# First version of a hand-synchronised one-layer LM tower (token embedding, decay scan, ternary feed-forward) on five engines with a rolled loop

A Trainium2 kernel in raw Bass, reviewed for correctness before it was run.

## The reference

~~~python
import numpy as np
import jax
import jax.numpy as jnp
def _softmax(x, axis=-1):
    return jax.nn.softmax(x, axis=axis)
def _gelu(x):
    return jax.nn.gelu(x, approximate=True)
def _silu(x):
    return jax.nn.silu(x)
def _sigmoid(x):
    return jax.nn.sigmoid(x)
def _layernorm(x, axis=-1, eps=1e-05):
    m = jnp.mean(x, axis=axis, keepdims=True)
    v = jnp.var(x, axis=axis, keepdims=True)
    return (x - m) / jnp.sqrt(v + eps)
def _scatter_add(tgt, idx, src, axis=0):
    return tgt.at[idx].add(src)
def _segment_sum(src, seg, n):
    return jax.ops.segment_sum(src, seg, n)
kernel_name = 'mk_lm_tower_d1_tok_ids1024_r4_20980b'
def setup_inputs(seed: int=0):
    np.random.seed(seed)
    _w = jnp.asarray
    def _rec_inputs():
        import jax
        import jax.numpy as jnp
        _rk = jax.random.key(seed)
        x = jax.random.randint(jax.random.fold_in(_rk, 1), (8, 2048), 0, 12564, jnp.int32)
        return x
    x = _rec_inputs()
    def _L0_tok_setup():
        import jax, jax.numpy as jnp
        import numpy as np
        VOCAB = 50257
        NUM_DIM = 256
        BATCH = 4
        SEQ = 1024
        key = jax.random.key(seed)
        k_tok, k_w, k_b = jax.random.split(key, 3)
        tokens = jax.random.randint(k_tok, (BATCH, SEQ), 0, VOCAB)
        weight = jax.random.normal(k_w, (NUM_DIM, VOCAB), dtype=jnp.float32) * 0.02
        bias = jax.random.normal(k_b, (NUM_DIM,), dtype=jnp.float32) * 0.02
        return {'tokens': tokens, 'weight': weight, 'bias': bias}
    _L0_tok_all = _L0_tok_setup()
    _L0_tok_in = {k: v for k, v in _L0_tok_all.items() if k in ('weight', 'bias')}
    del _L0_tok_all
    def _L0_attn_setup():
        import jax, jax.numpy as jnp
        import numpy as np
        D = 256
        N = 64
        EPS = 1e-06
        key = jax.random.key(seed)
        ks = jax.random.split(key, 10)
        sD = 1.0 / np.sqrt(D)
        sN = 1.0 / np.sqrt(N)
        x = jax.random.normal(ks[0], (8, 1024, D), dtype=jnp.float32)
        A_log = jax.random.normal(ks[1], (N,), dtype=jnp.float32)
        WB = jax.random.uniform(ks[2], (N, D), jnp.float32, -sD, sD)
        bB = jax.random.uniform(ks[3], (N,), jnp.float32, -sD, sD)
        WC = jax.random.uniform(ks[4], (N, D), jnp.float32, -sD, sD)
        bC = jax.random.uniform(ks[5], (N,), jnp.float32, -sD, sD)
        Wd = jax.random.uniform(ks[6], (1, D), jnp.float32, -sD, sD)
        bd = jax.random.uniform(ks[7], (1,), jnp.float32, -sD, sD)
        Wo = jax.random.uniform(ks[8], (D, N), jnp.float32, -sN, sN)
        bo = jax.random.uniform(ks[9], (D,), jnp.float32, -sN, sN)
        return {'x': x, 'A_log': A_log, 'WB': WB, 'bB': bB, 'WC': WC, 'bC': bC, 'Wd': Wd, 'bd': bd, 'Wo': Wo, 'bo': bo}
    _L0_attn_all = _L0_attn_setup()
    _L0_attn_in = {k: v for k, v in _L0_attn_all.items() if k in ('A_log', 'WB', 'bB', 'WC', 'bC', 'Wd', 'bd', 'Wo', 'bo')}
    del _L0_attn_all
    def _L0_ffn_setup():
        import jax, jax.numpy as jnp
        import numpy as np
        LN_EPS = 1e-05
        def layer_norm(x, g, b):
            mu = jnp.mean(x, axis=-1, keepdims=True)
            var = jnp.mean(jnp.square(x - mu), axis=-1, keepdims=True)
            return (x - mu) * jax.lax.rsqrt(var + LN_EPS) * g + b
        def ternary_quant(w):
            scale = 1.0 / jnp.clip(jnp.mean(jnp.abs(w)), 1e-05)
            wq = jnp.clip(jnp.round(w * scale), -1.0, 1.0) / scale
            return w + jax.lax.stop_gradient(wq - w)
        key = jax.random.key(seed)
        ks = jax.random.split(key, 3)
        dim, hidden = (256, 1024)
        B, S = (8, 256)
        x = jax.random.normal(ks[0], (B, S, dim), dtype=jnp.float32)
        w1 = jax.random.normal(ks[1], (hidden, dim), dtype=jnp.float32) * 0.02
        w2 = jax.random.normal(ks[2], (dim, hidden), dtype=jnp.float32) * 0.02
        return {'x': x, 'ln1_g': jnp.ones((dim,), jnp.float32), 'ln1_b': jnp.zeros((dim,), jnp.float32), 'w1': w1, 'b1': jnp.zeros((hidden,), jnp.float32), 'ln2_g': jnp.ones((hidden,), jnp.float32), 'ln2_b': jnp.zeros((hidden,), jnp.float32), 'w2': w2, 'b2': jnp.zeros((dim,), jnp.float32)}
    _L0_ffn_all = _L0_ffn_setup()
    _L0_ffn_in = {k: v for k, v in _L0_ffn_all.items() if k in ('ln1_g', 'ln1_b', 'w1', 'b1', 'ln2_g', 'ln2_b', 'w2', 'b2')}
    del _L0_ffn_all
    return {'x': x, 'L0_tok_weight': _L0_tok_in['weight'], 'L0_tok_bias': _L0_tok_in['bias'], 'L0_attn_A_log': _L0_attn_in['A_log'], 'L0_attn_WB': _L0_attn_in['WB'], 'L0_attn_bB': _L0_attn_in['bB'], 'L0_attn_WC': _L0_attn_in['WC'], 'L0_attn_bC': _L0_attn_in['bC'], 'L0_attn_Wd': _L0_attn_in['Wd'], 'L0_attn_bd': _L0_attn_in['bd'], 'L0_attn_Wo': _L0_attn_in['Wo'], 'L0_attn_bo': _L0_attn_in['bo'], 'L0_ffn_ln1_g': _L0_ffn_in['ln1_g'], 'L0_ffn_ln1_b': _L0_ffn_in['ln1_b'], 'L0_ffn_w1': _L0_ffn_in['w1'], 'L0_ffn_b1': _L0_ffn_in['b1'], 'L0_ffn_ln2_g': _L0_ffn_in['ln2_g'], 'L0_ffn_ln2_b': _L0_ffn_in['ln2_b'], 'L0_ffn_w2': _L0_ffn_in['w2'], 'L0_ffn_b2': _L0_ffn_in['b2']}
def reference(x, L0_tok_weight, L0_tok_bias, L0_attn_A_log, L0_attn_WB, L0_attn_bB, L0_attn_WC, L0_attn_bC, L0_attn_Wd, L0_attn_bd, L0_attn_Wo, L0_attn_bo, L0_ffn_ln1_g, L0_ffn_ln1_b, L0_ffn_w1, L0_ffn_b1, L0_ffn_ln2_g, L0_ffn_ln2_b, L0_ffn_w2, L0_ffn_b2):
    import jax
    import jax.numpy as jnp
    def _L0_tok_ref(tokens, weight, bias):
        import jax, jax.numpy as jnp
        import numpy as np
        VOCAB = 50257
        NUM_DIM = 256
        BATCH = 4
        SEQ = 1024
        table = weight.T
        return jnp.take(table, tokens, axis=0) + bias
    def _L0_attn_ref(x, A_log, WB, bB, WC, bC, Wd, bd, Wo, bo):
        import jax, jax.numpy as jnp
        import numpy as np
        D = 256
        N = 64
        EPS = 1e-06
        A = -jax.nn.softplus(A_log)
        B_t = jnp.einsum('bld,nd->bln', x, WB) + bB
        _C_proj = jnp.einsum('bld,nd->bln', x, WC) + bC
        Delta = jax.nn.softplus(jnp.einsum('bld,nd->bln', x, Wd) + bd)
        dA = jnp.exp(A * Delta)
        dB = (dA - 1.0) / (A + EPS) * B_t
        conv = jnp.cumprod(dA, axis=1)
        ones = jnp.ones_like(dA[:, :1, :])
        Ct = jnp.concatenate([ones, conv[:, :-1, :]], axis=1)
        z = dB / (Ct + EPS)
        s = jnp.cumsum(z, axis=1)
        X_state = Ct * s
        Y = jnp.einsum('bln,dn->bld', Ct * X_state, Wo) + bo
        return Y
    def _L0_ffn_ref(x, ln1_g, ln1_b, w1, b1, ln2_g, ln2_b, w2, b2):
        import jax, jax.numpy as jnp
        import numpy as np
        LN_EPS = 1e-05
        def layer_norm(x, g, b):
            mu = jnp.mean(x, axis=-1, keepdims=True)
            var = jnp.mean(jnp.square(x - mu), axis=-1, keepdims=True)
            return (x - mu) * jax.lax.rsqrt(var + LN_EPS) * g + b
        def ternary_quant(w):
            scale = 1.0 / jnp.clip(jnp.mean(jnp.abs(w)), 1e-05)
            wq = jnp.clip(jnp.round(w * scale), -1.0, 1.0) / scale
            return w + jax.lax.stop_gradient(wq - w)
        h = layer_norm(x, ln1_g, ln1_b)
        h = jnp.einsum('bsd,hd->bsh', h, ternary_quant(w1)) + b1
        h = jax.nn.gelu(h, approximate=False)
        h = layer_norm(h, ln2_g, ln2_b)
        out = jnp.einsum('bsh,dh->bsd', h, ternary_quant(w2)) + b2
        return out
    h = _L0_tok_ref(x, L0_tok_weight, L0_tok_bias)
    h = h + _L0_attn_ref(_layernorm(h, axis=-1), L0_attn_A_log, L0_attn_WB, L0_attn_bB, L0_attn_WC, L0_attn_bC, L0_attn_Wd, L0_attn_bd, L0_attn_Wo, L0_attn_bo)
    h = h + _L0_ffn_ref(_layernorm(h, axis=-1), L0_ffn_ln1_g, L0_ffn_ln1_b, L0_ffn_w1, L0_ffn_b1, L0_ffn_ln2_g, L0_ffn_ln2_b, L0_ffn_w2, L0_ffn_b2)
    return h
_drawn_inputs = setup_inputs
def setup_inputs(seed=0):
    import zlib
    import numpy as np
    out = dict(_drawn_inputs(seed))
    spreads = {'L0_ffn_ln1_g': (1.0, 0.2),
     'L0_ffn_ln1_b': (0.0, 0.1),
     'L0_ffn_b1': (0.0, 0.1),
     'L0_ffn_ln2_g': (1.0, 0.2),
     'L0_ffn_ln2_b': (0.0, 0.1),
     'L0_ffn_b2': (0.0, 0.1)}
    factors = {'L0_attn_bB': 8.0}
    for name, (base, spread) in spreads.items():
        noise = np.random.default_rng([zlib.crc32(name.encode()), seed]).standard_normal(out[name].shape)
        drawn = base * np.exp(spread * noise) if base else spread * noise
        out[name] = jnp.asarray(drawn.astype(out[name].dtype))
    for name, factor in factors.items():
        out[name] = (out[name] * factor).astype(out[name].dtype)
    return out
~~~

## The kernel

A first version; none has passed the check yet.

The kernel runs the whole tower as a software pipeline over 16 units, each holding 512 positions of two batch rows, with the middle units in a runtime loop on every engine. The recurrence is computed as exponentials of a running sum of Delta, with a Newton-corrected reciprocal, and the two batch rows are stacked on the partitions. The feed-forward uses exact ternary fp16 weights against hi/lo fp16 splits of the activations. The second layer norm is folded in after the product, using extra weight columns for the mean and a ones-matmul for the squares. Monotonic semaphores, waited on with values computed from the unit number, order everything.

~~~python
from contextlib import ExitStack
import concourse.bass as bass
from concourse import mybir
ALU = mybir.AluOpType
ACT = mybir.ActivationFunctionType
AX = mybir.AxisListType
F32 = mybir.dt.float32
F16 = mybir.dt.float16
I32 = mybir.dt.int32
P = 128
D = 256
KD = D // P
N = 64
HID = 1024
KH = HID // P
BATCH, SEQ = 8, 2048
TG = 512
TILES = TG // P
UT = 2 * TILES
CHUNKS = SEQ // TG
PAIRS = BATCH // 2
UNITS = PAIRS * CHUNKS
WO = D + 2
TINY = 7
LN_EPS = 1e-5
EPS = 1e-6
XS = 16.0
US = 32.0
class Unit:
    def __init__(self, pair, k):
        self.n = pair * CHUNKS + k
        self.slot = k % CHUNKS
        self.pair = pair + k // CHUNKS
def zero(x):
    return isinstance(x, int) and x == 0
def schedule(eng, stage):
    stage(0, 0, 9)
    with eng.Fori(0, PAIRS - 1) as pair:
        for k in range(1, CHUNKS + 1):
            stage(pair, k, 9)
    for k in range(1, CHUNKS):
        stage(PAIRS - 1, k, CHUNKS - 1 - k)
def lm_tower(nc, tokens, table, tok_bias, a_log, b_bias, d_bias, proj_w, wo_t, bo, ln1_g, ln1_b, w1_t, b1, ln2_g,
             ln2_b, w2_t, b2, out):
    with ExitStack() as ctx:
        def sb(name, shape, dt=F32):
            return ctx.enter_context(nc.sbuf_tensor(name, shape, dt))
        def ps(name):
            return ctx.enter_context(nc.psum_tensor(name, [P, TG], F32))
        def sem(name):
            return ctx.enter_context(nc.semaphore(name))
        ident = sb("ident", [P, P])
        ones = sb("ones", [P, P])
        ones_row = sb("ones_row", [P, TG])
        eps_col = sb("eps_col", [P, 1])
        half = sb("half", [P, UT])
        tok_bias_b = sb("tok_bias_b", [P, D])
        bo_b = sb("bo_b", [P, D])
        b2_b = sb("b2_b", [P, D])
        end_bias_b = sb("end_bias_b", [P, D])
        colsum_b = sb("colsum_b", [P, D])
        proj = sb("proj", [P, KD, 4 * N])
        wo2 = sb("wo2", [P, D])
        t1 = sb("t1", [P, KD, HID], F16)
        t2 = sb("t2", [P, KH, WO], F16)
        absum = sb("absum", [P, 2])
        wscale = sb("wscale", [P, 2])
        winv = sb("winv", [P, 2])
        gelu_scale = sb("gelu_scale", [P, 1])
        alpha_scale = sb("alpha_scale", [P, 1])
        a_col = sb("a_col", [P, 1])
        a_soft = sb("a_soft", [P, 1])
        a_neg = sb("a_neg", [P, 1])
        a_inv = sb("a_inv", [P, 1])
        bb_col = sb("bb_col", [P, 1])
        bd_col = sb("bd_col", [P, 1])
        g1_col = sb("g1_col", [P, KD])
        g1_s = sb("g1_s", [P, KD])
        b1n_col = sb("b1n_col", [P, KD])
        b1_col = sb("b1_col", [P, KH])
        b1_eff = sb("b1_eff", [P, KH])
        g2_col = sb("g2_col", [P, KH])
        b2n_col = sb("b2n_col", [P, KH])
        g2_zero = sb("g2_zero", [P, KH])
        g2_some = sb("g2_some", [P, KH])
        g2_safe = sb("g2_safe", [P, KH])
        g2_s = sb("g2_s", [P, KH])
        g2_inv = sb("g2_inv", [P, KH])
        idx = sb("idx", [P, CHUNKS, UT], I32)
        E = sb("E", [P, CHUNKS, UT, D])
        st1 = sb("st1", [P, UT, 6])
        mv1 = sb("mv1", [P, UT, 2])
        rs1 = sb("rs1", [P, UT])
        xn = sb("xn", [P, UT, D])
        xnT = sb("xnT", [P, KD, 2, TG])
        xb = sb("xb", [P, TG])
        xa = sb("xa", [P, TG])
        delta = sb("delta", [P, TG])
        dsum = sb("dsum", [P, 2, TG + 1])
        dA = sb("dA", [P, TG])
        ct = sb("ct", [P, TG])
        ct2 = sb("ct2", [P, TG])
        lc = sb("lc", [P, TG])
        r0 = sb("r0", [P, TG])
        er = sb("er", [P, TG])
        rn = sb("rn", [P, TG])
        zz = sb("zz", [P, TG])
        ssum = sb("ssum", [P, 2, TG])
        G = sb("G", [P, TG])
        st2 = sb("st2", [P, UT, 6])
        mv2 = sb("mv2", [P, UT, 2])
        rs2 = sb("rs2", [P, UT])
        xn2 = sb("xn2", [P, UT, D])
        x_hi = sb("x_hi", [P, 2, KD, TG], F16)
        x_lo = sb("x_lo", [P, 2, KD, TG], F16)
        gf = sb("gf", [P, KH, TG])
        sq = sb("sq", [P, KH, TG])
        sq4 = sb("sq4", [P, KH // 2, TG])
        sq1 = sb("sq1", [P, TG])
        u_hi = sb("u_hi", [P, 2, KH, TG], F16)
        u_lo = sb("u_lo", [P, 2, KH, TG], F16)
        po = sb("po", [P, TILES, WO])
        s_sum = sb("s_sum", [P, TILES])
        s_mean = sb("s_mean", [P, TILES])
        s_msq = sb("s_msq", [P, TILES])
        s_var = sb("s_var", [P, TILES])
        s_rs = sb("s_rs", [P, TILES])
        s_alpha = sb("s_alpha", [P, TILES])
        s_beta = sb("s_beta", [P, TILES])
        fin = sb("fin", [P, 2, D])
        w1_f, w2_f = [u_lo[:, g, :, :].rearrange("p a b -> p (a b)").bitcast(F32).rearrange("p (k n) -> p k n", k=k)
                      for g, k in ((0, KD), (1, KH))]
        scratch = gf[:, 0:4, :].rearrange("p a b -> p (a b)")
        wide = sq[:, 0:2, :].rearrange("p a b -> p (a b)").rearrange("p (k n) -> p k n", k=KH)
        wide2 = sq[:, 2:4, :].rearrange("p a b -> p (a b)").rearrange("p (k n) -> p k n", k=KH)
        T = [ps("T0"), ps("T1")]
        H = [ps("H0"), ps("H1")]
        O = [ps("O0"), ps("O1")]
        X = [ps("X0"), ps("X1")]
        SQ_PS = O[0][:, 300:300 + TILES]
        small_in = sem("small_in")
        w_in = sem("w_in")
        idx_in = [sem(f"idx_in{c}") for c in range(CHUNKS)]
        gathered = [sem(f"gathered{c}") for c in range(CHUNKS)]
        stored = [sem(f"stored{c}") for c in range(CHUNKS)]
        pool_const = sem("pool_const")
        prep_v = sem("prep_v")
        prep_a = sem("prep_a")
        abs_ps = sem("abs_ps")
        bias_ps = sem("bias_ps")
        h_ready = sem("h_ready")
        st1_done = sem("st1_done")
        mv1_done = sem("mv1_done")
        rs1_sum = sem("rs1_sum")
        rs1_done = sem("rs1_done")
        xn_done = sem("xn_done")
        bo_added = sem("bo_added")
        xt_ps = sem("xt_ps")
        xt_a = sem("xt_a")
        xt_v = sem("xt_v")
        proj_ps = sem("proj_ps")
        xb_done = sem("xb_done")
        xa_done = sem("xa_done")
        delta_done = sem("delta_done")
        carry_done = sem("carry_done")
        dsum_done = sem("dsum_done")
        dA_done = sem("dA_done")
        ct_done = sem("ct_done")
        lc_done = sem("lc_done")
        r0_done = sem("r0_done")
        ct2_done = sem("ct2_done")
        er_done = sem("er_done")
        rn_done = sem("rn_done")
        v_done = sem("v_done")
        z_done = sem("z_done")
        ssum_done = sem("ssum_done")
        g_done = sem("g_done")
        y_ps = sem("y_ps")
        h2_done = sem("h2_done")
        st2_done = sem("st2_done")
        mv2_done = sem("mv2_done")
        rs2_sum = sem("rs2_sum")
        rs2_done = sem("rs2_done")
        xn2_done = sem("xn2_done")
        end_added = sem("end_added")
        x2_ps = sem("x2_ps")
        x_hi_done = sem("x_hi_done")
        x_lo_done = sem("x_lo_done")
        hid_ps = sem("hid_ps")
        gelu_done = sem("gelu_done")
        sq_done = sem("sq_done")
        u_hi_done = sem("u_hi_done")
        u_done = sem("u_done")
        sq_sum = sem("sq_sum")
        o_ps = sem("o_ps")
        po_done = sem("po_done")
        sq_ps = sem("sq_ps")
        tiny = sem("tiny")
        s_rs_done = sem("s_rs_done")
        fin_q = sem("fin_q")
        out_done = sem("out_done")
        held_v, held_p = sem("held_v"), sem("held_p")
        small = [(a_col, a_log), (bb_col, b_bias), (bd_col, d_bias), (g1_col, ln1_g), (b1n_col, ln1_b),
                 (b1_col, b1), (g2_col, ln2_g), (b2n_col, ln2_b), (wo2, wo_t)]
        rows = [(tok_bias_b, tok_bias), (bo_b, bo), (b2_b, b2)]
        SMALL = 16 * (len(small) + len(rows) + 1)
        block = ctx.enter_context(nc.Block())
        @block.sync
        def _(sp):
            def load_idx(v):
                if not zero(v.pair):
                    sp.wait_ge(gathered[v.slot], v.pair * (16 * UT))
                sp.dma_start(idx[:, v.slot, :], tokens[bass.ds(v.pair * CHUNKS + v.slot, 1), :, :].rearrange(
                    "a p t -> (a p) t")).then_inc(idx_in[v.slot], 16)
            def store(v, g):
                sp.wait_ge(out_done, v.n * UT + (g + 1) * TILES)
                dst = out[bass.ds(v.pair * 2 + g, 1), v.slot * TG:(v.slot + 1) * TG, :].rearrange(
                    "a (t p) d -> p (a t) d", p=P)
                sp.dma_start(dst, E[:, v.slot, g * TILES:(g + 1) * TILES, :]).then_inc(stored[v.slot], 16)
            for c in range(CHUNKS - 1):
                load_idx(Unit(0, c))
            sp.dma_start(w1_f[:, :, :], w1_t.rearrange("(k p) n -> p k n", p=P)).then_inc(w_in, 16)
            sp.dma_start(w2_f[:, :, :], w2_t.rearrange("(k p) n -> p k n", p=P)).then_inc(w_in, 16)
            for dst, src in rows:
                sp.dma_start(dst[:, :], src.partition_broadcast(P)).then_inc(small_in, 16)
            for dst, src in small:
                sp.dma_start(dst[:, :], src).then_inc(small_in, 16)
            sp.dma_start(proj[:, :, :], proj_w.rearrange("(k p) n -> p k n", p=P)).then_inc(small_in, 16)
            def stage(pair, k, left):
                if left >= 3:
                    load_idx(Unit(pair, k + 3))
                if k or not zero(pair):
                    store(Unit(pair, k - 1), 1)
                store(Unit(pair, k), 0)
            schedule(sp, stage)
            store(Unit(PAIRS - 1, CHUNKS - 1), 1)
            for c in range(CHUNKS):
                sp.wait_ge(stored[c], 32 * PAIRS)
        @block.gpsimd
        def _(pool):
            nc.gpsimd.memset(ones[:, :], 1.0).then_inc(pool_const, 1)
            nc.gpsimd.memset(ones_row[:, :], 1.0).then_inc(pool_const, 1)
            nc.gpsimd.memset(half[:, :], -0.5).then_inc(pool_const, 1)
            pool.wait_ge(pool_const, 3)
            nc.gpsimd.affine_select(out=ident[:, :], in_=ones[:, :], pattern=[[-1, P]], compare_op=ALU.is_equal,
                                    fill=0.0, base=0, channel_multiplier=1).then_inc(pool_const, 1)
            def gather(v):
                pool.wait_ge(idx_in[v.slot], (v.pair + 1) * 16)
                if not zero(v.pair):
                    pool.wait_ge(stored[v.slot], v.pair * 32)
                pool.sem_inc(held_p, 1)
                for t in range(UT):
                    nc.gpsimd.indirect_dma_start(
                        out=E[:, v.slot, t, :], out_offset=None, in_=table,
                        in_offset=bass.IndirectOffsetOnAxis(ap=idx[:, v.slot, t:t + 1], axis=0),
                    ).then_inc(gathered[v.slot], 16)
            def add_row(v, row):
                return nc.gpsimd.tensor_tensor(E[:, v.slot, :, :], E[:, v.slot, :, :],
                                               row[:, :].unsqueeze(1).broadcast_to([P, UT, D]), ALU.add)
            def embed(v):
                pool.wait_ge(gathered[v.slot], (v.pair + 1) * (16 * UT))
                add_row(v, tok_bias_b).then_inc(h_ready, 1)
            def norm1(v):
                pool.wait_ge(mv1_done, v.n + 1)
                pool.sem_inc(held_p, 1)
                nc.gpsimd.tensor_scalar(rs1[:, :], mv1[:, :, 1], 1.0, LN_EPS, ALU.mult, ALU.add).then_inc(rs1_sum, 1)
                pool.wait_ge(rs1_sum, v.n + 1)
                nc.gpsimd.tensor_tensor(rs1[:, :], rs1[:, :], half[:, :], ALU.pow).then_inc(rs1_done, 1)
            def add_bo(v):
                pool.wait_ge(xn_done, v.n * 2 + 2)
                add_row(v, bo_b).then_inc(bo_added, 1)
            def norm2(v):
                pool.wait_ge(mv2_done, v.n + 1)
                pool.sem_inc(held_p, 1)
                nc.gpsimd.tensor_scalar(rs2[:, :], mv2[:, :, 1], 1.0 + LN_EPS, LN_EPS * LN_EPS, ALU.mult,
                                        ALU.add).then_inc(rs2_sum, 1)
                pool.wait_ge(rs2_sum, v.n + 1)
                nc.gpsimd.tensor_tensor(rs2[:, :], rs2[:, :], half[:, :], ALU.pow).then_inc(rs2_done, 1)
            def add_end(v):
                pool.wait_ge(xn2_done, v.n * 2 + 2)
                add_row(v, end_bias_b).then_inc(end_added, 1)
            def sum_squares(n):
                pool.wait_ge(sq_done, n * KH + KH)
                nc.gpsimd.tensor_tensor(sq4[:, :, :], sq[:, 0:4, :], sq[:, 4:8, :], ALU.add).then_inc(sq_sum, 1)
                pool.wait_ge(sq_sum, n * 3 + 1)
                nc.gpsimd.tensor_tensor(sq4[:, 0:2, :], sq4[:, 0:2, :], sq4[:, 2:4, :], ALU.add).then_inc(sq_sum, 1)
                pool.wait_ge(sq_sum, n * 3 + 2)
                if not zero(n):
                    pool.wait_ge(sq_ps, n)
                nc.gpsimd.tensor_tensor(sq1[:, :], sq4[:, 0, :], sq4[:, 1, :], ALU.add).then_inc(sq_sum, 1)
            def root_hidden(n):
                pool.wait_ge(tiny, n * TINY + 5)
                nc.gpsimd.tensor_tensor(s_rs[:, :], s_var[:, :], half[:, 0:TILES], ALU.pow).then_inc(s_rs_done, 1)
            for c in range(3):
                gather(Unit(0, c))
            pool.wait_ge(pool_const, 4)
            pool.wait_ge(small_in, SMALL)
            embed(Unit(0, 0))
            norm1(Unit(0, 0))
            add_bo(Unit(0, 0))
            embed(Unit(0, 1))
            norm2(Unit(0, 0))
            add_end(Unit(0, 0))
            norm1(Unit(0, 1))
            add_bo(Unit(0, 1))
            def stage(pair, k, left):
                n = Unit(pair, k).n
                if not zero(n):
                    root_hidden(n * 2 - 1)
                if left >= 2:
                    embed(Unit(pair, k + 2))
                sum_squares(n * 2)
                if left >= 3:
                    gather(Unit(pair, k + 3))
                if left >= 2:
                    norm1(Unit(pair, k + 2))
                root_hidden(n * 2)
                if left >= 1:
                    norm2(Unit(pair, k + 1))
                sum_squares(n * 2 + 1)
                if left >= 1:
                    add_end(Unit(pair, k + 1))
                if left >= 2:
                    add_bo(Unit(pair, k + 2))
            schedule(pool, stage)
            root_hidden(UNITS * 2 - 1)
        @block.scalar
        def _(act):
            def copy_xt(v):
                for h in range(2):
                    act.wait_ge(xt_ps, v.n * 2 + (h + 1))
                    if not zero(v.n):
                        act.wait_ge(proj_ps, v.n)
                    nc.scalar.copy(xnT[:, 0, h, :], T[0][:, :]).then_inc(xt_a, 1)
            def softplus_part(v):
                act.wait_ge(proj_ps, v.n + 1)
                if not zero(v.n):
                    act.wait_ge(delta_done, v.n)
                nc.scalar.activation(xb[0:N, :], X[0][N:P, :], ACT.Identity, bias=bd_col[N:P, :]).then_inc(xb_done, 1)
                nc.scalar.activation(xb[N:P, :], X[1][0:N, :], ACT.Identity, bias=bd_col[0:N, :]).then_inc(xb_done, 1)
                act.wait_ge(xb_done, v.n * 2 + 2)
                nc.scalar.activation(xa[:, :], xb[:, :], ACT.Abs).then_inc(xa_done, 1)
                act.wait_ge(xa_done, v.n * 3 + 1)
                nc.scalar.activation(xa[:, :], xa[:, :], ACT.Exp, scale=-1.0).then_inc(xa_done, 1)
                act.wait_ge(xa_done, v.n * 3 + 2)
                nc.scalar.activation(xa[:, :], xa[:, :], ACT.Ln, bias=1.0).then_inc(xa_done, 1)
            def decay_part(v):
                act.wait_ge(delta_done, v.n + 1)
                if not zero(v.n):
                    act.wait_ge(v_done, v.n)
                nc.scalar.activation(dA[:, :], delta[:, :], ACT.Exp, scale=a_neg[:, :]).then_inc(dA_done, 1)
                act.wait_ge(dsum_done, v.n + 1)
                if not zero(v.n):
                    act.wait_ge(er_done, v.n)
                nc.scalar.activation(ct[:, :], dsum[:, v.slot % 2, 0:TG], ACT.Exp, scale=a_neg[:, :]).then_inc(ct_done, 1)
                act.wait_ge(ct_done, v.n + 1)
                nc.scalar.activation(lc[:, :], ct[:, :], ACT.Ln, bias=eps_col[:, :]).then_inc(lc_done, 1)
                act.wait_ge(lc_done, v.n + 1)
                if not zero(v.n):
                    act.wait_ge(rn_done, v.n)
                nc.scalar.activation(r0[:, :], lc[:, :], ACT.Exp, scale=-1.0).then_inc(r0_done, 1)
                if not zero(v.n):
                    act.wait_ge(g_done, v.n)
                nc.scalar.activation(ct2[:, :], ct[:, :], ACT.Square).then_inc(ct2_done, 1)
            def high_x(v, g):
                n = v.n * 2 + g
                act.wait_ge(x2_ps, n + 1)
                if not zero(v.n):
                    act.wait_ge(hid_ps, (n - 1) * KH)
                for k in range(KD):
                    nc.scalar.activation(x_hi[:, g, k, :], T[k][:, :], ACT.Identity,
                                         scale=g1_s[:, k:k + 1]).then_inc(x_hi_done, 1)
            def gelu(v, g):
                n = v.n * 2 + g
                def square(m):
                    act.wait_ge(gelu_done, n * KH + (m + 1))
                    nc.scalar.activation(sq[:, m, :], gf[:, m, :], ACT.Square).then_inc(sq_done, 1)
                for m in range(KH):
                    act.wait_ge(hid_ps, n * KH + (m + 1))
                    if not zero(n):
                        act.wait_ge(u_done, n * KH + (m + 1 - KH))
                        act.wait_ge(sq_done, n * KH + (m + 1 - KH))
                    nc.scalar.activation(gf[:, m, :], H[m % 2][:, :], ACT.Gelu, scale=gelu_scale[:, :],
                                         bias=b1_eff[:, m:m + 1]).then_inc(gelu_done, 1)
                    if m == 0 and not zero(n):
                        act.wait_ge(sq_sum, n * 3 - 2)
                    if m:
                        square(m - 1)
                square(KH - 1)
            def copy_out(v, g, t):
                n = v.n * 2 + g
                act.wait_ge(o_ps, n * TILES + (t + 1))
                if not zero(n):
                    act.wait_ge(out_done, n * TILES + (t + 1 - TILES))
                nc.scalar.copy(po[:, t, :], O[t % 2][:, 0:WO]).then_inc(po_done, 1)
            nc.scalar.preload_act_table_set("natural_log_exp_and_others")
            act.wait_ge(small_in, SMALL)
            nc.scalar.activation(a_soft[:, :], a_col[:, :], ACT.Abs).then_inc(prep_a, 1)
            act.wait_ge(prep_a, 1)
            nc.scalar.activation(a_soft[:, :], a_soft[:, :], ACT.Exp, scale=-1.0).then_inc(prep_a, 1)
            act.wait_ge(prep_a, 2)
            nc.scalar.activation(a_soft[:, :], a_soft[:, :], ACT.Ln, bias=1.0).then_inc(prep_a, 1)
            copy_xt(Unit(0, 0))
            softplus_part(Unit(0, 0))
            decay_part(Unit(0, 0))
            def stage(pair, k, left):
                u, after = Unit(pair, k), Unit(pair, k + 1)
                high_x(u, 0)
                if left >= 1:
                    copy_xt(after)
                gelu(u, 0)
                if left >= 1:
                    nc.scalar.preload_act_table_set("natural_log_exp_and_others")
                    softplus_part(after)
                copy_out(u, 0, 0)
                copy_out(u, 0, 1)
                if left >= 1:
                    decay_part(after)
                copy_out(u, 0, 2)
                copy_out(u, 0, 3)
                high_x(u, 1)
                gelu(u, 1)
                for t in range(TILES):
                    copy_out(u, 1, t)
            schedule(act, stage)
        @block.vector
        def _(dve):
            steps = [0]
            def link(ins):
                steps[0] += 1
                ins.then_inc(prep_v, 1)
                dve.wait_ge(prep_v, steps[0])
            dve.wait_ge(w_in, 32)
            link(nc.vector.memset(eps_col[:, :], EPS))
            link(nc.vector.tensor_reduce(absum[:, 0:1], w1_f[:, :, :], AX.XY, ALU.add, apply_absolute_value=True))
            link(nc.vector.tensor_reduce(absum[:, 1:2], w2_f[:, :, :], AX.XY, ALU.add, apply_absolute_value=True))
            assert steps[0] == ABSUM_STEPS
            dve.wait_ge(abs_ps, 1)
            link(nc.vector.tensor_scalar(wscale[:, :], X[0][:, 0:2], 1.0 / (D * HID), 1e-5, ALU.mult, ALU.max))
            link(nc.vector.reciprocal(winv[:, :], wscale[:, :]))
            link(nc.vector.tensor_scalar(gelu_scale[:, :], wscale[:, 0:1], 1.0 / XS, None, ALU.mult))
            link(nc.vector.tensor_scalar(alpha_scale[:, :], wscale[:, 1:2], 1.0 / US, None, ALU.mult))
            for i, (w, c) in enumerate(((w1_f, KD), (w2_f, KH))):
                flat = w.rearrange("p a b -> p (a b)")
                link(nc.vector.tensor_scalar(scratch, flat, winv[:, i:i + 1], 0.5, ALU.mult, ALU.is_gt))
                link(nc.vector.tensor_scalar(flat, flat, winv[:, i:i + 1], -0.5, ALU.mult, ALU.is_lt))
                link(nc.vector.tensor_tensor(flat, scratch, flat, ALU.subtract))
            link(nc.vector.tensor_copy(t1[:, :, :], w1_f[:, :, :]))
            dve.wait_ge(small_in, SMALL)
            link(nc.vector.tensor_scalar(g2_zero[:, :], g2_col[:, :], 0.0, None, ALU.is_equal))
            link(nc.vector.tensor_scalar(g2_some[:, :], g2_zero[:, :], -1.0, 1.0, ALU.mult, ALU.add))
            link(nc.vector.tensor_tensor(g2_safe[:, :], g2_col[:, :], g2_zero[:, :], ALU.add))
            link(nc.vector.tensor_scalar(g2_s[:, :], g2_safe[:, :], US, None, ALU.mult))
            link(nc.vector.reciprocal(g2_inv[:, :], g2_safe[:, :]))
            for k in range(KH):
                link(nc.vector.tensor_scalar(t2[:, k, 0:D], w2_f[:, k, :], g2_some[:, k:k + 1], None, ALU.mult))
            link(nc.vector.tensor_copy(t2[:, :, D], g2_inv[:, :]))
            link(nc.vector.tensor_tensor(t2[:, :, D + 1], g2_inv[:, :], t2[:, :, D], ALU.subtract))
            link(nc.vector.tensor_copy(wide, g2_col[:, :].unsqueeze(2).broadcast_to([P, KH, P])))
            link(nc.vector.tensor_copy(wide2, b2n_col[:, :].unsqueeze(2).broadcast_to([P, KH, P])))
            assert steps[0] == WIDE_STEPS
            link(nc.vector.tensor_scalar(g1_s[:, :], g1_col[:, :], XS, None, ALU.mult))
            dve.wait_ge(prep_a, 3)
            link(nc.vector.scalar_tensor_tensor(a_neg[:, :], a_col[:, :], 0.0, a_soft[:, :], ALU.max, ALU.add))
            link(nc.vector.tensor_scalar(a_neg[:, :], a_neg[:, :], -1.0, None, ALU.mult))
            link(nc.vector.tensor_scalar(a_inv[:, :], a_neg[:, :], EPS, -1.0, ALU.add, ALU.mult))
            link(nc.vector.reciprocal(a_inv[:, :], a_inv[:, :]))
            dve.wait_ge(bias_ps, 1)
            link(nc.vector.scalar_tensor_tensor(b1_eff[:, :], T[0][:, 0:KH], wscale[:, 0:1], b1_col[:, :], ALU.mult,
                                                ALU.add))
            link(nc.vector.tensor_copy(colsum_b[:, :], X[0][:, 0:D]))
            link(nc.vector.scalar_tensor_tensor(end_bias_b[:, :], X[1][:, 0:D], wscale[:, 1:2], b2_b[:, :], ALU.mult,
                                                ALU.add))
            assert steps[0] == PREP_STEPS
            dve.wait_ge(pool_const, 4)
            def stats(v, st, mv, st_done, mv_done):
                for t in range(UT):
                    last = nc.vector.bn_stats(st[:, t, :], E[:, v.slot, t, :])
                last.then_inc(st_done, 1)
                dve.wait_ge(st_done, v.n + 1)
                dve.sem_inc(held_v, 1)
                for t in range(UT):
                    last = nc.vector.bn_aggr(mv[:, t, :], st[:, t, :])
                last.then_inc(mv_done, 1)
            def normalise(v, dst, mv, rs, done):
                for t in range(UT):
                    last = nc.vector.tensor_scalar(dst[:, t, :], E[:, v.slot, t, :], mv[:, t, 0:1], rs[:, t:t + 1],
                                                   ALU.subtract, ALU.mult)
                    if t % TILES == TILES - 1:
                        last.then_inc(done, 1)
            def stats1(v):
                dve.wait_ge(h_ready, v.n + 1)
                stats(v, st1, mv1, st1_done, mv1_done)
            def normalise1(v):
                dve.wait_ge(rs1_done, v.n + 1)
                if not zero(v.n):
                    dve.wait_ge(xt_ps, v.n * 2)
                normalise(v, xn, mv1, rs1, xn_done)
            def copy_xt(v):
                for h in range(2):
                    dve.wait_ge(xt_ps, v.n * 2 + (h + 1))
                    if not zero(v.n):
                        dve.wait_ge(proj_ps, v.n)
                    nc.vector.tensor_copy(xnT[:, 1, h, :], T[1][:, :]).then_inc(xt_v, 1)
            def recurrence(v):
                b = v.slot % 2
                dve.wait_ge(xa_done, v.n * 3 + 3)
                if not zero(v.n):
                    dve.wait_ge(dA_done, v.n)
                nc.vector.scalar_tensor_tensor(delta[:, :], xb[:, :], 0.0, xa[:, :], ALU.max, ALU.add).then_inc(delta_done, 1)
                if not zero(v.n):
                    dve.wait_ge(ct_done, v.n)
                if v.slot == 0:
                    nc.vector.memset(dsum[:, b, 0:1], 0.0).then_inc(carry_done, 1)
                else:
                    dve.wait_ge(dsum_done, v.n)
                    nc.vector.tensor_copy(dsum[:, b, 0:1], dsum[:, 1 - b, TG:TG + 1]).then_inc(carry_done, 1)
                dve.wait_ge(delta_done, v.n + 1)
                dve.wait_ge(carry_done, v.n + 1)
                nc.vector.tensor_tensor_scan(dsum[:, b, 1:TG + 1], ones_row[:, :], delta[:, :], dsum[:, b, 0:1],
                                             ALU.mult, ALU.add).then_inc(dsum_done, 1)
                dve.wait_ge(r0_done, v.n + 1)
                nc.vector.scalar_tensor_tensor(er[:, :], ct[:, :], EPS, r0[:, :], ALU.add, ALU.mult).then_inc(er_done, 1)
                dve.wait_ge(er_done, v.n + 1)
                nc.vector.scalar_tensor_tensor(rn[:, :], er[:, :], -2.0, r0[:, :], ALU.add, ALU.mult).then_inc(rn_done, 1)
                dve.wait_ge(rn_done, v.n + 1)
                nc.vector.scalar_tensor_tensor(zz[:, :], dA[:, :], -1.0, rn[:, :], ALU.add, ALU.mult).then_inc(v_done, 1)
                dve.wait_ge(v_done, v.n + 1)
                nc.vector.scalar_tensor_tensor(zz[0:N, :], X[0][0:N, :], bb_col[0:N, :], zz[0:N, :], ALU.add,
                                               ALU.mult).then_inc(z_done, 1)
                nc.vector.scalar_tensor_tensor(zz[N:P, :], X[1][N:P, :], bb_col[N:P, :], zz[N:P, :], ALU.add,
                                               ALU.mult).then_inc(z_done, 1)
                dve.wait_ge(z_done, v.n * 2 + 2)
                if v.slot:
                    dve.wait_ge(ssum_done, v.n)
                nc.vector.tensor_tensor_scan(ssum[:, b, :], ones_row[:, :], zz[:, :],
                                             ssum[:, 1 - b, TG - 1:TG] if v.slot else 0.0,
                                             ALU.mult, ALU.add).then_inc(ssum_done, 1)
                dve.wait_ge(ssum_done, v.n + 1)
                dve.wait_ge(ct2_done, v.n + 1)
                if not zero(v.n):
                    dve.wait_ge(y_ps, v.n * 4)
                nc.vector.scalar_tensor_tensor(G[:, :], ssum[:, b, :], a_inv[:, :], ct2[:, :], ALU.mult,
                                               ALU.mult).then_inc(g_done, 1)
            def residual(v):
                dve.wait_ge(bo_added, v.n + 1)
                for q in range(4):
                    dve.wait_ge(y_ps, v.n * 4 + (q + 1))
                    e = E[:, v.slot, 2 * q:2 * q + 2, :].rearrange("p t d -> p (t d)")
                    nc.vector.tensor_tensor(e, X[q % 2][:, :], e, ALU.add).then_inc(h2_done, 1)
            def stats2(v):
                dve.wait_ge(h2_done, v.n * 4 + 4)
                stats(v, st2, mv2, st2_done, mv2_done)
            def normalise2(v):
                dve.wait_ge(rs2_done, v.n + 1)
                if not zero(v.n):
                    dve.wait_ge(x2_ps, v.n * 2)
                normalise(v, xn2, mv2, rs2, xn2_done)
            def low_x(v, g):
                n = v.n * 2 + g
                if not zero(v.n):
                    dve.wait_ge(hid_ps, (n - 1) * KH)
                for k in range(KD):
                    dve.wait_ge(x_hi_done, n * 2 + (k + 1))
                    nc.vector.scalar_tensor_tensor(x_lo[:, g, k, :], T[k][:, :], g1_s[:, k:k + 1], x_hi[:, g, k, :],
                                                   ALU.mult, ALU.subtract).then_inc(x_lo_done, 1)
            def step(n, i, ins):
                ins.then_inc(tiny, 1)
                dve.wait_ge(tiny, n * TINY + i)
            def hidden_variance(n):
                dve.wait_ge(po_done, n * TILES + TILES)
                step(n, 1, nc.vector.tensor_tensor(s_sum[:, :], po[:, :, D], po[:, :, D + 1], ALU.add))
                step(n, 2, nc.vector.tensor_scalar(s_mean[:, :], s_sum[:, :], 1.0 / (US * HID), None, ALU.mult))
                step(n, 3, nc.vector.tensor_tensor(s_msq[:, :], s_mean[:, :], s_mean[:, :], ALU.mult))
                dve.wait_ge(sq_ps, n + 1)
                step(n, 4, nc.vector.scalar_tensor_tensor(s_var[:, :], SQ_PS, 1.0 / HID, s_msq[:, :], ALU.mult,
                                                          ALU.subtract))
                step(n, 5, nc.vector.tensor_scalar(s_var[:, :], s_var[:, :], 0.0, LN_EPS, ALU.max, ALU.add))
            def hidden_scales(n):
                dve.wait_ge(s_rs_done, n + 1)
                step(n, 6, nc.vector.tensor_scalar(s_alpha[:, :], s_rs[:, :], alpha_scale[:, :], None, ALU.mult))
                step(n, 7, nc.vector.scalar_tensor_tensor(s_beta[:, :], s_mean[:, :], -US, s_alpha[:, :], ALU.mult,
                                                          ALU.mult))
            def finish(v, g, t):
                n = v.n * 2 + g
                e = E[:, v.slot, g * TILES + t, :]
                dve.wait_ge(end_added, v.n + 1)
                nc.vector.scalar_tensor_tensor(fin[:, t % 2, :], colsum_b[:, :], s_beta[:, t:t + 1], e, ALU.mult,
                                               ALU.add).then_inc(fin_q, 1)
                dve.wait_ge(fin_q, n * TILES + (t + 1))
                nc.vector.scalar_tensor_tensor(e, po[:, t, 0:D], s_alpha[:, t:t + 1], fin[:, t % 2, :], ALU.mult,
                                               ALU.add).then_inc(out_done, 1)
            def split_hidden(v, g, before):
                n = v.n * 2 + g
                for m in range(KH):
                    dve.wait_ge(gelu_done, n * KH + (m + 1))
                    if m == 0 and not zero(v.n):
                        dve.wait_ge(o_ps, (n - 1) * TILES)
                    nc.vector.tensor_scalar(u_hi[:, g, m, :], gf[:, m, :], g2_s[:, m:m + 1], None,
                                            ALU.mult).then_inc(u_hi_done, 1)
                    dve.wait_ge(u_hi_done, n * KH + (m + 1))
                    nc.vector.scalar_tensor_tensor(u_lo[:, g, m, :], gf[:, m, :], g2_s[:, m:m + 1], u_hi[:, g, m, :],
                                                   ALU.mult, ALU.subtract).then_inc(u_done, 1)
                    if before is not None:
                        if m == 1:
                            hidden_variance(n - 1)
                        if m == 3:
                            hidden_scales(n - 1)
                        if m >= TILES:
                            finish(before, 1 - g, m - TILES)
            first = Unit(0, 0)
            stats1(first)
            normalise1(first)
            copy_xt(first)
            recurrence(first)
            residual(first)
            stats2(first)
            normalise2(first)
            stats1(Unit(0, 1))
            normalise1(Unit(0, 1))
            def stage(pair, k, left):
                u, after, then = Unit(pair, k), Unit(pair, k + 1), Unit(pair, k + 2)
                low_x(u, 0)
                if left >= 1:
                    copy_xt(after)
                split_hidden(u, 0, None if zero(u.n) else Unit(pair, k - 1))
                if left >= 1:
                    recurrence(after)
                if left >= 2:
                    stats1(then)
                low_x(u, 1)
                split_hidden(u, 1, u)
                if left >= 1:
                    residual(after)
                    stats2(after)
                if left >= 2:
                    normalise1(then)
                if left >= 1:
                    normalise2(after)
            schedule(dve, stage)
            last, n = Unit(PAIRS - 1, CHUNKS - 1), UNITS * 2 - 1
            hidden_variance(n)
            hidden_scales(n)
            for t in range(TILES):
                finish(last, 1, t)
        @block.tensor
        def _(pe):
            pe.wait_ge(pool_const, 4)
            pe.wait_ge(prep_v, ABSUM_STEPS)
            nc.tensor.matmul(X[0][:, 0:2], ones[:, :], absum[:, :], start=True, stop=True).then_inc(abs_ps, 1)
            pe.wait_ge(prep_v, WIDE_STEPS)
            for m in range(KH):
                for k in range(KD):
                    nc.tensor.matmul(T[0][:, m:m + 1], w1_f[:, k, m * P:(m + 1) * P], b1n_col[:, k:k + 1],
                                     start=(k == 0), stop=(k == KD - 1))
            for w, x in ((wide, X[0]), (wide2, X[1])):
                for k in range(KH):
                    last = nc.tensor.matmul(x[:, 0:D], w[:, k, :], w2_f[:, k, :], start=(k == 0), stop=(k == KH - 1))
            last.then_inc(bias_ps, 1)
            pe.wait_ge(prep_v, PREP_STEPS)
            def turn_embeddings(v, h):
                pe.wait_ge(xn_done, v.n * 2 + (h + 1))
                if h == 0:
                    if not zero(v.n):
                        pe.wait_ge(x_hi_done, v.n * 4 - 2)
                        pe.wait_ge(x_lo_done, v.n * 4 - 2)
                else:
                    pe.wait_ge(xt_a, v.n * 2 + 1)
                    pe.wait_ge(xt_v, v.n * 2 + 1)
                for k in range(KD):
                    for t in range(TILES):
                        last = nc.tensor.transpose(T[k][:, t * P:(t + 1) * P], xn[:, h * TILES + t, k * P:(k + 1) * P],
                                                   ident[:, :])
                last.then_inc(xt_ps, 1)
            def project(v):
                pe.wait_ge(xt_a, v.n * 2 + 2)
                pe.wait_ge(xt_v, v.n * 2 + 2)
                if not zero(v.n):
                    pe.wait_ge(h2_done, v.n * 4)
                for h in range(2):
                    for k in range(KD):
                        last = nc.tensor.matmul(X[h][:, :], proj[:, k, h * P:(h + 1) * P], xnT[:, k, h, :],
                                                start=(k == 0), stop=(k == KD - 1))
                last.then_inc(proj_ps, 1)
            def attention_out(v):
                pe.wait_ge(g_done, v.n + 1)
                for q in range(4):
                    h = q // 2
                    if q >= 2:
                        pe.wait_ge(h2_done, v.n * 4 + (q - 1))
                    for i in range(2):
                        t = (q % 2) * 2 + i
                        last = nc.tensor.matmul(X[q % 2][:, i * D:(i + 1) * D], G[h * N:(h + 1) * N, t * P:(t + 1) * P],
                                                wo2[h * N:(h + 1) * N, :], start=True, stop=True)
                    last.then_inc(y_ps, 1)
            def turn_stream(v, g):
                pe.wait_ge(xn2_done, v.n * 2 + (g + 1))
                if g == 0:
                    if not zero(v.n):
                        pe.wait_ge(x_hi_done, v.n * 4)
                        pe.wait_ge(x_lo_done, v.n * 4)
                    else:
                        pe.wait_ge(xt_a, 2)
                        pe.wait_ge(xt_v, 2)
                for k in range(KD):
                    for t in range(TILES):
                        last = nc.tensor.transpose(T[k][:, t * P:(t + 1) * P], xn2[:, g * TILES + t, k * P:(k + 1) * P],
                                                   ident[:, :])
                last.then_inc(x2_ps, 1)
            def square_sums(n):
                pe.wait_ge(sq_sum, n * 3 + 3)
                pe.wait_ge(po_done, n * TILES + 3)
                for t in range(TILES):
                    last = nc.tensor.matmul(SQ_PS[:, t:t + 1], sq1[:, t * P:(t + 1) * P], ones[:, 0:1], start=True,
                                            stop=True)
                last.then_inc(sq_ps, 1)
            def first_product(v, g):
                n = v.n * 2 + g
                pe.wait_ge(x_hi_done, n * 2 + 2)
                pe.wait_ge(x_lo_done, n * 2 + 2)
                for m in range(KH):
                    if not (zero(n) and m < 2):
                        pe.wait_ge(gelu_done, n * KH + (m - 1))
                    for k in range(KD):
                        for x in (x_hi, x_lo):
                            last = nc.tensor.matmul(H[m % 2][:, :], t1[:, k, m * P:(m + 1) * P], x[:, g, k, :],
                                                    start=(k == 0 and x is x_hi), stop=(k == KD - 1 and x is x_lo))
                    last.then_inc(hid_ps, 1)
            def second_product(v, g):
                n = v.n * 2 + g
                if not zero(n):
                    pe.wait_ge(tiny, n * TINY - 3)
                for t in range(TILES):
                    if not (zero(n) and t < 2):
                        pe.wait_ge(po_done, n * TILES + (t - 1))
                    for k in range(KH):
                        if t == 0:
                            pe.wait_ge(u_done, n * KH + (k + 1))
                        for x in (u_hi, u_lo):
                            last = nc.tensor.matmul(O[t % 2][:, 0:WO], x[:, g, k, t * P:(t + 1) * P], t2[:, k, :],
                                                    start=(k == 0 and x is u_hi), stop=(k == KH - 1 and x is u_lo))
                    last.then_inc(o_ps, 1)
            first = Unit(0, 0)
            for h in range(2):
                turn_embeddings(first, h)
            project(first)
            attention_out(first)
            def stage(pair, k, left):
                u, after = Unit(pair, k), Unit(pair, k + 1)
                turn_stream(u, 0)
                if left >= 1:
                    for h in range(2):
                        turn_embeddings(after, h)
                    project(after)
                if not zero(u.n):
                    square_sums(u.n * 2 - 1)
                first_product(u, 0)
                second_product(u, 0)
                if left >= 1:
                    pe.wait_ge(xt_a, after.n * 2 + 2)
                    pe.wait_ge(xt_v, after.n * 2 + 2)
                else:
                    pe.wait_ge(x_hi_done, u.n * 4 + 2)
                    pe.wait_ge(x_lo_done, u.n * 4 + 2)
                turn_stream(u, 1)
                square_sums(u.n * 2)
                first_product(u, 1)
                if left >= 1:
                    attention_out(after)
                second_product(u, 1)
            schedule(pe, stage)
            square_sums(UNITS * 2 - 1)
ABSUM_STEPS = 3
WIDE_STEPS = 3 + 4 + 6 + 1 + 5 + KH + 4
PREP_STEPS = WIDE_STEPS + 1 + 4 + 3
def kernel(x, L0_tok_weight, L0_tok_bias, L0_attn_A_log, L0_attn_WB, L0_attn_bB, L0_attn_WC, L0_attn_bC, L0_attn_Wd,
           L0_attn_bd, L0_attn_Wo, L0_attn_bo, L0_ffn_ln1_g, L0_ffn_ln1_b, L0_ffn_w1, L0_ffn_b1, L0_ffn_ln2_g,
           L0_ffn_ln2_b, L0_ffn_w2, L0_ffn_b2):
    import numpy as np
    import concourse.bacc as bacc
    from concourse.bass_utils import run_bass_kernel_spmd
    def twice(a):
        return np.concatenate([a, a]).reshape(P, 1)
    def column(a):
        return np.ascontiguousarray(np.asarray(a).reshape(-1, P).T)
    wb, wd = np.asarray(L0_attn_WB).T, np.repeat(np.asarray(L0_attn_Wd).T, N, axis=1)
    wo = np.asarray(L0_attn_Wo).T
    arrays = {
        "tokens": np.ascontiguousarray(np.asarray(x).reshape(PAIRS, 2, CHUNKS, TILES, P).transpose(0, 2, 4, 1, 3)
                                       .reshape(UNITS, P, UT)),
        "table": np.ascontiguousarray(np.asarray(L0_tok_weight).T),
        "tok_bias": np.asarray(L0_tok_bias),
        "a_log": twice(np.asarray(L0_attn_A_log)),
        "b_bias": twice(np.asarray(L0_attn_bB)),
        "d_bias": np.repeat(np.asarray(L0_attn_bd), P).reshape(P, 1),
        "proj_w": np.ascontiguousarray(np.concatenate([wb, wd, wd, wb], axis=1)),
        "wo_t": np.ascontiguousarray(np.concatenate([wo, wo])),
        "bo": np.asarray(L0_attn_bo),
        "ln1_g": column(L0_ffn_ln1_g),
        "ln1_b": column(L0_ffn_ln1_b),
        "w1_t": np.ascontiguousarray(np.asarray(L0_ffn_w1).T),
        "b1": column(L0_ffn_b1),
        "ln2_g": column(L0_ffn_ln2_g),
        "ln2_b": column(L0_ffn_ln2_b),
        "w2_t": np.ascontiguousarray(np.asarray(L0_ffn_w2).T),
        "b2": np.asarray(L0_ffn_b2),
    }
    nc = bacc.Bacc("TRN2", target_bir_lowering=False, num_devices=1)
    given = {k: nc.dram_tensor(k, a.shape, mybir.dt.from_np(a.dtype), kind="ExternalInput").ap()
             for k, a in arrays.items()}
    out = nc.dram_tensor("out", (BATCH, SEQ, D), F32, kind="ExternalOutput").ap()
    lm_tower(nc, out=out, **given)
    return run_bass_kernel_spmd(nc, [arrays], core_ids=[0]).results[0]["out"]
~~~

## The check

The check is the build for the chip, then a run in the instruction-level simulator with its race detector on. The run must end, and the outputs must be finite and agree with the reference within bounds. The ways it can end:

A. it passes
B. a data race: two accesses to the same memory (SBUF, PSUM or DRAM) that nothing orders, a PSUM bank conflict among them
C. a semaphore race: a wait that different increments can meet, or an increment or clear that is not ordered with a wait and can change what the wait sees
D. deadlock or hang: instructions wait on each other for ever, whether the build finds the cycle, the simulator stops, or the run times out
E. NaN or inf turns up in an output or on the way
F. wrong values: finite, but they differ from the reference by more than the check allows
G. a read of memory that was never written or still holds another tile's data, or an access out of bounds
H. the build refuses the kernel: no space, an operand or instruction that the hardware rules do not allow, or a check of the builder such as low-precision accumulation
I. the chip stops the program with an error

## The review, before the run

**Loop algebra.** `schedule` gives 1 + 3·4 + 3 = 16 stages. `zero()` is true only for a Python 0, and units inside the loop always have n ≥ 1, so no wait is wrongly dropped. The last gather is issued at n = 12 for unit 15. `slot` stays a Python integer, so the scan resets exactly at slot 0.

**Prep counts.** DVE links reach 3, 31 and 39, which match the three asserted constants. `SMALL` is 16·13 = 208 for 13 DMAs. `w1_f`/`w2_f` overlay `u_lo`, `scratch` overlays `gf` and `wide` overlays `sq`. PE's reads finish before `bias_ps`, which DVE waits for.

**PSUM (8 banks, all used).**
- T: `turn_embeddings` waits for x_hi/x_lo ≥ 4n+2 of the previous unit. `turn_stream(u, 1)` follows `xt_a`/`xt_v`. ACT and DVE never read one T bank together, because `low_x` waits for `x_hi_done` per k.
- X: `project` waits for `h2_done ≥ 4n`. `attention_out` waits for `g_done`, and for `h2_done` from q = 2.
- H: product m waits for `gelu_done ≥ 8j+m-1`, which is gelu m-2.
- O: `SQ_PS` shares bank O[0]. `square_sums` waits for `po_done ≥ 4j+3`, and the next `second_product` waits for `tiny ≥ 7j-3`, which is step 4 of the previous half, the read. The start flag clears bits across the bank (the Trainium skill, "PSUM — Partial Sum Buffer"), but no O[0] sum is open then.

**SBUF reuse.**
- `E`: gather → h_ready → xn_done → bo_added → h2_done → xn2_done → end_added → out_done → stored → next gather. This chain is closed.
- `po` waits for `out_done` of the previous half. `gf` waits for `u_done` and `sq_done`. `sq` waits for `sq_sum ≥ 3j-2`. `sq1` waits for `sq_ps`.
- `dsum`/`ssum` alternate by slot. The carry waits for `dsum_done`, and the overwrite waits for `ct_done`.
- `ct` is rewritten after `er_done`. The ACT read by `ct2` is covered through `delta_done`, since DVE had waited for `ct2_done`.
- `rs1`/`mv1` are covered by `add_bo`'s wait on `xn_done`, and `rs2`/`mv2` by `add_end`'s on `xn2_done`.
- `last.then_inc` groups need only in-order completion within one engine.

**Semaphores.** Each compute semaphore has one incrementing engine. Several DMAs share `gathered`, `stored`, `small_in` and `w_in`, but waits are for full batches (128, 32, 208, 32), so no partial sum can satisfy one.

**Deadlock, stage n.** Pool's `root_hidden(2n-1)` needs DVE at m = 1, which needs PE's `square_sums(2n-1)`; that precedes `first_product`. `gather(n+3)` needs `store(n-1, 1)`, which needs `finish` at m ≥ 4 and therefore that `root_hidden`, already issued. `attention_out(n+1)` blocks PE on `residual`, but DVE reaches it without `second_product(n, 1)`. The tail with left = 2, 1, 0 skips matching work on all engines.

**Space.** Large tensors sum to about 200 kB, plus 1–3 kB of columns. That is below the roughly 208 KiB usable per partition (the Trainium skill, "SBUF — State Buffer"), though not by much.

**Numerics.** `rn` is -1/(Ct+eps) and `a_inv` is -1/(A+eps), so the signs cancel. When Ct underflows, Ln still sees 1e-6, and `zz` is about 1e6, finite. The merged double norm, var·(1+eps)+eps², is exact. Strict ±0.5 thresholds match round-half-even. Zero `ln2_g` is guarded. `XS`, `US` and `wscale` cancel in `gelu_scale`, `s_alpha` and `s_beta`. The variance is clamped before `pow`.

**Least trusted.** Builder acceptance comes first: `"a (t p) d -> p (a t) d"` merges a unit dim with a mismatched stride, Pool runs `ALU.pow`, and there are many register-valued waits. Next is the race detector's view of groups where only the last instruction signals. No ordering gap was found in the code itself.

A 61%, B 8%, C 4%, D 4%, E 2%, F 7%, G 2%, H 11%, I 1%

Forecast: A

## The result

The version passed the check.

## Why

No earlier version or run with a part left out is shown. The pass settles that the build accepted the kernel, the run ended, the race detector raised nothing that failed it, and the outputs agreed. What orders each place is read from the code, and every slip below is not run.

**E, the longest chain.** Each slot passes through gather, three Pool row additions, DVE residual and finish, store and the next gather. Every handover has its own semaphore, up to `pool.wait_ge(stored[v.slot], v.pair * 32)`. Two stores of 16 each make 32 per unit, so only both together satisfy it. Waiting for half of that would let a gather overwrite rows still being stored.

**Pool order against a cycle.** `root_hidden(n * 2 - 1)` stands first in the Pool stage and `gather(Unit(pair, k + 3))` after it. For n ≥ 1 the gathered slot was unit n-1's. Its second store needs `finish`, which needs `hidden_scales`, which waits for `s_rs_done` from that `root_hidden`. If the gather stood first, it would wait on a root queued behind it on the same engine, and Pool would hang.

**Bank O[0].** The square sums sit in columns 300 to 303 of the bank whose columns 0 to 257 hold the product. `pe.wait_ge(po_done, n * TILES + 3)` holds the sums until tile 2, the last one in O[0], has been copied. `pe.wait_ge(tiny, n * TINY - 3)` equals 7(n-1)+4, the step that reads the sums. Without it the next product could write the bank during that DVE read. The columns differ, so the harm would be a bank conflict, not overwritten sums.

**Banks T.** For unit n+1, `v.n * 4 - 2` is 4n+2, so both engines have read the first half of unit n before the new transposes arrive. Two counts less would leave that half's reads unordered with the overwrite. ACT and DVE take turns per bank through `dve.wait_ge(x_hi_done, n * 2 + (k + 1))`.

**sq4.** The first addition of a half overwrites what the third addition of the previous half read, and Pool does not wait for that directly. It is ordered through PE: `square_sums` waits for `n * 3 + 3` and precedes the next `first_product`. That product gates the gelus, the squares and so `sq_done`.

**fin.** Slot `t % 2` is rewritten two tiles later with no wait on `out_done`. The wait on `fin_q` for tile t+1 covers it, because that increment comes after tile t's reader on the same in-order engine.

**Space.** The tensors of 128 bytes or more add up to a little over 200,000 bytes per partition. The smaller ones add about 0.7 kB before any padding, and 208 KiB is 212,992 bytes.

**Numbers.** `rn` is -1/(Ct+eps) after one Newton step and `a_inv` is -1/(A+eps), so the signs cancel in G. `ct` uses `dsum[:, v.slot % 2, 0:TG]`, the exclusive sum, which matches the reference's shifted product; `1:TG + 1` would shift the decay by one position. With XS and US the scales cancel, and var·(1+eps)+eps² is the exact merged double norm.

The evidence does not settle the error margin, how much the fp16 splits and the Newton step contribute to it, or whether the `held_v` and `held_p` increments are needed. Nothing waits on those two.

## On a chip

The pass does not show how closely the chip's table-driven Exp, Ln and Gelu match the simulator's. The Trainium skill, "ScalarE: Activation LUTs", gives exp a generation budget of 400 ULP, and the reciprocal here is exp(-ln), which only one Newton step refines. Run time and agreement on a chip rest on nothing shown.

## The review in hindsight

The forecast was right. It was decided by following the reuse of T, X, O and `E` with counts, and by tracing one stage for a cycle: "that precedes `first_product`" and "`root_hidden`, already issued". Its chief doubts, builder acceptance and the detector's view of groups signalled only by their last instruction, were fairly held and did not come true.

One attribution is right but leaves out a step. "`rs1`/`mv1` are covered by `add_bo`'s wait on `xn_done`" holds directly for `rs1`, which Pool writes. DVE writes `mv1`, and the wait on Pool reaches that writer through the next `embed`, which stands after `add_bo` on Pool and posts the `h_ready` that `stats1` waits for. Pool's read of `mv1` is covered more directly by DVE's own `dve.wait_ge(rs1_done, v.n + 1)`, posted after Pool has read `mv1`.

The review also passed over `fin` and `sq4`, whose reuse has no direct wait, and the `held_v` and `held_p` increments. Both reuses are closed, but "No ordering gap was found" was written without showing them.

## What to carry to other kernels

In a hand-synchronised pipeline, work each wait value out for a concrete unit and name the instruction it stands for, separately for each engine that writes the buffer. Where a reused buffer has no direct wait, look for an indirect chain, or for a wait on a later increment from the same in-order engine, before calling it a race. When DMAs share a semaphore, wait for the full batch, and check that no DMA of a later batch can already be counting on it. When two results share a PSUM bank, order the accesses by bank even if the columns differ.
